# A change to a kernel

A Trainium2 kernel in Tile for eight cores. Each change is traced through the code before it is run; then its result is given, and at the end why.

## The inputs

From the reference program:

~~~python
kernel_name = 'mk_xattn_ffn_d1_seqx_r8_70d7e3'
~~~

The reference program's inputs, by name, type and shape, before any split over the cores:

~~~text
x: bfloat16 [128, 64, 128]
ctx_1024: bfloat16 [128, 64, 128]
L0_xattn_W_diff: bfloat16 [128, 128]
L0_xattn_b_diff: bfloat16 [128]
L0_xattn_ln_g: bfloat16 [128]
L0_xattn_ln_b: bfloat16 [128]
L0_xattn_W1: bfloat16 [512, 128]
L0_xattn_b1: bfloat16 [512]
L0_xattn_W2: bfloat16 [128, 512]
L0_xattn_b2: bfloat16 [128]
L0_ffn_weight: bfloat16 [128, 128]
L0_ffn_bias: bfloat16 [128]
~~~

## The kernel

This version passes the check below.

~~~python
import heapq
import concourse.bass as bass
import concourse.tile as tile
from concourse import mybir
from concourse.libnrt import get_dma_mask_from_physical, logical_to_physical_core_id
from concourse.libnrt import PhysicalAddress
BF = mybir.dt.bfloat16
F32 = mybir.dt.float32
U16 = mybir.dt.uint16
F16 = mybir.dt.float16
ACT = mybir.ActivationFunctionType
ALU = mybir.AluOpType
AX = mybir.AxisListType
POOL = mybir.EngineType.Pool
SP = mybir.EngineType.SP
EPS = 1e-8
LN_EPS = 1e-5
D = 128
SHIFT = 0.5 / 0.499
U_EPS = EPS / 0.499
U_FLOOR = EPS * 2.0 * 128.3
def input_shard_spec():
    c = ("core_a", "core_b", "hbm")
    return {"x": (c, None, None), "ctx_1024": (c, None, None)}
NOSYNC = mybir.DependencyInfo(mybir.DependencyClass.NoSync, mybir.DependencyReason.DATA)
NQ = 4
LAT = {"V": 0.13, "S": 0.15, "T": 0.22, "G": 0.08, "Q": 0.0}
BANKS = 7
LATER = 1.5
WARM_COLS, WARM_US, FILL = 3500, 3.4, 512
class Op:
    def __init__(self, alts, reads, writes, prio):
        self.alts = alts
        self.late, self.early = prio >= 20, prio < 19
        self.quarter, self.bias = (prio % 5 if prio % 1 == 0 else 2), 0.2 * prio
        self.reads, self.writes = reads, writes
        self.banks = {k for k in (*reads, *writes) if k.startswith("ps.")}
        self.deps, self.nexts, self.end = set(), [], None
class Plan:
    def __init__(self):
        self.ops, self.writers, self.users, self.arrive = [], {}, {}, {}
    def add(self, eng, dur, fn, reads=(), writes=(), prio=0.0, after=()):
        return self.either([(eng, dur, fn)], reads, writes, prio, after)
    def either(self, alts, reads=(), writes=(), prio=0.0, after=()):
        op = Op(alts, tuple(reads), tuple(writes), prio)
        for k in op.reads:
            op.deps |= set(self.writers.get(k, ()))
            if k not in self.writers and k not in self.arrive:
                raise KeyError(k)
        for k in op.writes:
            if k in self.users:
                op.deps |= set(self.users[k])
            self.writers.setdefault(k, []).append(op)
        for k in {*op.reads, *op.writes}:
            self.users.setdefault(k, []).append(op)
        op.deps |= set(after)
        op.deps.discard(op)
        op.at = max([self.arrive.get(k, 0.0) for k in op.reads], default=0.0)
        self.ops.append(op)
        return op
    def rank(self):
        for op in reversed(self.ops):
            op.tail = min(a[1] * (0.6 if a[0] == "T" else 1.0) for a in op.alts)
            op.tail += max([o.tail + 0.15 for o in op.nexts], default=0.0)
            op.prio = LATER * op.quarter + op.bias - op.tail
    def simulate(self):
        free = {"V": 2.1, "S": 2.9, "T": 0.8, "G": 2.3}
        held, order, now = set(), [], 0.0
        left = {k: len(v) for k, v in self.users.items()}
        frees, streamed, last = [], [], {}
        for i, op in enumerate(self.ops):
            op.index, op.waits, op.nexts, op.end = i, len(op.deps), [], None
        for op in self.ops:
            for d in op.deps:
                d.nexts.append(op)
        self.rank()
        ready = [op for op in self.ops if not op.waits]
        early = sum(o.early for o in self.ops)
        while ready:
            while frees and frees[0][0] <= now:
                held.discard(heapq.heappop(frees)[1])
            best, soonest = None, None
            for op in ready:
                need = sum(k not in held for k in op.banks)
                if need and len(held) + need > BANKS - (2 if op.late and early else 0):
                    continue
                for alt in op.alts:
                    eng = alt[0]
                    t = max(op.at, free[eng])
                    for d in op.deps:
                        t = max(t, d.end + (LAT[d.eng] if d.eng != eng or eng == "V" else 0.0))
                    for k in op.banks:
                        for e, end in last.get(k, {}).items():
                            if e != eng:
                                t = max(t, end + LAT[e])
                    if t > now + 1e-9:
                        soonest = t if soonest is None else min(soonest, t)
                    elif best is None or (op.prio, op.index, alt[1]) < best[:3]:
                        best = (op.prio, op.index, alt[1], op, alt)
            if best is None and free["T"] <= now:
                while streamed and streamed[0][0] < now - WARM_US:
                    streamed.pop(0)
                if sum(c for _, c in streamed) < WARM_COLS:
                    order.append(None)
                    free["T"] = now + FILL / 2000
                    streamed.append((now, FILL))
                    continue
            if best is None:
                nexts = [t for t in (soonest, frees[0][0] if frees else None) if t is not None]
                if not nexts:
                    raise RuntimeError("no op can start")
                nexts += [free["T"]] if free["T"] > now else []
                now = max(min(nexts), now + 1e-6)
                continue
            op = best[3]
            op.eng, op.dur, op.fn = best[4]
            if op.eng == "T":
                streamed.append((now, op.dur * 1200))
                op.dur *= 0.6
            ready.remove(op)
            for o in op.nexts:
                o.waits -= 1
                if not o.waits:
                    ready.append(o)
            early -= op.early
            op.start, op.end = now, now + op.dur
            free[op.eng] = op.end
            order.append(op)
            for k in {*op.reads, *op.writes}:
                left[k] -= 1
                if k.startswith("ps."):
                    held.add(k)
                    last.setdefault(k, {})[op.eng] = op.end
                    if not left[k]:
                        heapq.heappush(frees, (op.end, k))
        return order
    def run(self, filler):
        for op in self.simulate():
            (op.fn if op else filler)()
def kernel(tc, ins, outs):
    nc = tc.nc
    V, S, G, T = nc.vector, nc.scalar, nc.gpsimd, nc.tensor
    x = ins["x"][:, :, :].rearrange("b s d -> (b s) d").rearrange("(q t p) d -> p q t d", q=NQ, t=2)
    ctx = ins["ctx_1024"][:, :, :].rearrange("b s d -> (b s) d").rearrange("(q t p) d -> p q t d", q=NQ, t=2)
    o4 = outs[0][:, :, :].rearrange("b s d -> (b s) d").rearrange("(r q p j) d -> p q r (j d)", q=NQ, p=128, j=2)
    plan = Plan()
    add, at = plan.add, plan.arrive
    with (
        tc.tile_pool(name="const", bufs=1) as cp,
        tc.tile_pool(name="ps", bufs=BANKS, space=bass.MemoryType.PSUM) as pp,
    ):
        def sb(name, shape, dt=BF):
            return cp.tile(shape, dt, name=name)
        PS = {}
        warm = pp.tile([128, 512], F32, name="warm", tag="warm", bufs=1)
        def bank(name, shape, dt=F32):
            if name not in PS:
                PS[name] = pp.tile(shape, dt, name=name.replace(".", "_"), tag="ps")
            return PS[name]
        every = sb("every", [128, NQ, 8, 256])
        mine = sb("mine", [128, NQ, 256])
        coll = tc.collective(
            replica_groups=[list(range(8))], shared_outs=[every[:]], sems=NQ + 1
        )
        cc = coll.__enter__()
        xs = sb("xs", [128, NQ, 2, D])
        cs = sb("cs", [128, NQ, 2, D])
        wd = sb("wd", [128, D])
        w1 = sb("w1", [128, 4, D])
        w2 = sb("w2", [128, 4, 128])
        wq = sb("wq", [128, D])
        vec = sb("vec", [128, D])
        V.memset(vec[:], 0.0)
        nc.sync.dma_start(out=xs[:, 0], in_=x[:, 0])
        S.dma_start(out=xs[:, 1], in_=x[:, 1])
        nc.sync.dma_start(out=xs[:, 2:4], in_=x[:, 2:4])
        S.dma_start(out=cs[:, 0:2], in_=ctx[:, 0:2])
        nc.sync.dma_start(out=cs[:, 2:4], in_=ctx[:, 2:4])
        nc.sync.dma_start(out=wd[:], in_=ins["L0_xattn_W_diff"][:, :])
        for k, n in enumerate(["L0_xattn_b_diff", "L0_xattn_b2", "L0_xattn_ln_g", "L0_xattn_ln_b", "L0_ffn_bias"]):
            nc.sync.dma_start(out=vec[k : k + 1, :], in_=ins[n][:].unsqueeze(0))
        nc.sync.dma_start(out=vec[5:9, :], in_=ins["L0_xattn_b1"][:].rearrange("(c k) -> c k", k=128))
        nc.sync.dma_start(out=w1[:], in_=ins["L0_xattn_W1"][:, :].rearrange("(c p) d -> p c d", p=128))
        nc.sync.dma_start(out=w2[:], in_=ins["L0_xattn_W2"][:, :].rearrange("o (c k) -> o c k", k=128))
        nc.sync.dma_start(out=wq[:], in_=ins["L0_ffn_weight"][:, :])
        at.update(x0=2.4, x1=2.9, x2=3.5, x3=3.5, c0=4.1, c1=4.1, c2=4.8, c3=4.8)
        at.update(wd=5.0, vec=7.0, w1=8.0, w2=8.5, wq=9.0)
        eye = sb("eye", [128, 384])
        ident = eye[:, 128:256]
        negid = sb("negid", [128, 128])
        cent = sb("cent", [128, 128])
        mean_w = sb("mean_w", [128, 128])
        ii = sb("ii", [128, 64])
        s01 = sb("s01", [128, 1])
        mhalf = sb("mhalf", [128, 2], F32)
        sgn = sb("sgn", [128, 2, 2], F32)
        eps_t = sb("eps_t", [128, 1], F32)
        lsel = sb("lsel", [128, 4, 128])
        lam = [sb(f"lam{h}", [128, 4, 66], F16) for h in range(NQ)]
        order = tc.manual_schedule()
        order.__enter__()
        G.memset(eye[:], 0.0)
        G.affine_select(out=ident[:], in_=ident[:], compare_op=ALU.not_equal, fill=1.0,
                        base=0, pattern=[[-1, 128]], channel_multiplier=1)
        V.memset(mhalf[:], -0.5)
        V.memset(sgn[:, 0], D ** -0.5)
        V.memset(sgn[:, 1], -(D ** -0.5))
        V.memset(eps_t[:], LN_EPS)
        V.memset(mean_w[:], 1.0 / 128)
        for h in range(NQ):
            V.memset(lam[h][:, :, 64:66], 1.0)
        V.tensor_scalar(out=negid[:], in0=ident[:], scalar1=-1.0, scalar2=None, op0=ALU.mult)
        V.tensor_scalar(out=cent[:], in0=ident[:], scalar1=-1.0 / 128, scalar2=None, op0=ALU.add)
        V.tensor_tensor(out=ii[:], in0=ident[:, 0:64], in1=ident[:, 64:128], op=ALU.add)
        V.tensor_tensor(out=s01[:], in0=ident[:, 0:1], in1=ident[:, 1:2], op=ALU.add)
        G.memset(lsel[:], 0.0)
        def bcast(col, n):
            return col.broadcast_to([128, n])
        def rep(row):
            return row.unsqueeze(1).broadcast_to([128, 2, 128])
        def evac(dst, src, reads, writes, prio, cols=256, half=1):
            plan.either([("S", 0.05 + cols / 1200, lambda: S.copy(dst, src())),
                         ("V", 0.065 + cols / (960 * half), lambda: V.tensor_copy(out=dst, in_=src()))], reads, writes, prio)
        def quantize(dst, src, n, name, reads, prio):
            e, s = sb("qe" + name, [128, n]), sb("qs" + name, [128, n])
            a, b = 0.07 + n / 3840, 0.07 + n / 1920
            add("V", a, lambda: V.tensor_scalar(out=e[:].bitcast(U16), in0=src.bitcast(U16), scalar1=0x7F80,
                                                scalar2=None, op0=ALU.bitwise_and), reads, ["qe" + name], prio)
            add("V", a, lambda: V.tensor_scalar(out=e[:], in0=e[:], scalar1=2.0**-6, scalar2=24.0, op0=ALU.max,
                                                op1=ALU.mult), ["qe" + name], ["qf" + name], prio)
            add("V", b, lambda: V.tensor_tensor(out=s[:], in0=src, in1=e[:], op=ALU.add),
                ["qf" + name], ["qs" + name], prio)
            add("V", b, lambda: V.tensor_tensor(out=dst, in0=s[:], in1=e[:], op=ALU.subtract),
                ["qs" + name], ["q" + name], prio)
        vect = sb("vect", [128, 128])
        vecc = sb("vecc", [128, 128])
        colf = sb("colf", [128, 1], F32)
        wdt = sb("wdt", [128, 128])
        w1t = sb("w1t", [128, 4, 128])
        w1g = sb("w1g", [128, 4, 128])
        w2t = sb("w2t", [128, 4, 128])
        wqc = sb("wqc", [128, 128])
        wqq = sb("wqq", [128, 128])
        wqt = sb("wqt", [128, 128])
        gb = sb("gb", [128, 128])
        lnb = sb("lnb", [128, 128])
        xb = sb("xb", [128, NQ, 2, D])
        def weights_a(prio):
            def pe1():
                T.matmul(bank("ps.wd", [128, 128])[:], lhsT=wd[:], rhs=cent[:], start=True, stop=True)
            add("T", 0.11, pe1, ["wd"], ["ps.wd"], prio)
            add("V", 0.2, lambda: V.tensor_copy(out=wdt[:], in_=PS["ps.wd"][:]), ["ps.wd"], ["wdt"], prio)
            def pe2():
                p = bank("ps.vt", [128, 128], BF)
                T.transpose(p[:], vec[:], ident[:])
                p = bank("ps.gl", [128, 256])
                T.matmul(p[:, 0:128], lhsT=bcast(ident[:, 2:3], 128), rhs=vec[:], start=True, stop=True)
                T.matmul(p[:, 128:256], lhsT=bcast(ident[:, 3:4], 128), rhs=vec[:], start=True, stop=True)
            add("T", 0.33, pe2, ["vec"], ["ps.vt", "ps.gl"], prio)
            add("V", 0.2, lambda: V.tensor_copy(out=vect[:], in_=PS["ps.vt"][:]), ["ps.vt"], ["vect"], prio)
            add("S", 0.16, lambda: S.copy(gb[:], PS["ps.gl"][:, 0:128]), ["ps.gl"], ["gb"], prio)
            add("S", 0.16, lambda: S.copy(lnb[:], PS["ps.gl"][:, 128:256]), ["ps.gl"], ["lnb"], prio)
            def pe3():
                T.matmul(bank("ps.vc", [128, 128])[:], lhsT=vect[:], rhs=cent[:], start=True, stop=True)
            add("T", 0.11, pe3, ["vect"], ["ps.vc"], prio)
            add("V", 0.2, lambda: V.tensor_copy(out=vecc[:], in_=PS["ps.vc"][:]), ["ps.vc"], ["vecc"], prio)
            add("V", 0.07, lambda: V.tensor_copy(out=colf[:], in_=vect[:, 2:3]), ["vect"], ["colf"], prio)
            for h in range(NQ):
                add("G", 0.62, lambda h=h: G.tensor_tensor(out=xb[:, h], in0=xs[:, h], in1=rep(lnb[:]), op=ALU.add),
                    ["lnb", f"x{h}"], [f"xb{h}"], prio)
        def weights_b(prio):
            def cpy():
                for c in range(4):
                    G.tensor_copy(out=lsel[:, c, 69 + c : 70 + c], in_=vect[:, 3:4])
            add("G", 0.5, cpy, ["vect"], ["lsel"], prio)
            def pe1():
                p = bank("ps.w1", [128, 4, 128], BF)
                for c in range(4):
                    T.transpose(p[:, c], w1[:, c], ident[:])
            add("T", 0.43, pe1, ["w1"], ["ps.w1"], prio)
            evac(w1t[:], lambda: PS["ps.w1"][:], ["ps.w1"], ["w1t"], prio, 512, 2)
            add("V", 0.26, lambda: V.tensor_scalar(out=w1g[:], in0=w1t[:], scalar1=colf[:], scalar2=None, op0=ALU.mult),
                ["w1t", "colf"], ["w1g"], prio)
            def pe2():
                p = bank("ps.w2", [128, 4, 128])
                for c in range(4):
                    T.matmul(p[:, c], lhsT=w2[:, c], rhs=cent[:], start=True, stop=True)
            add("T", 0.43, pe2, ["w2"], ["ps.w2"], prio)
            evac(w2t[:], lambda: PS["ps.w2"][:], ["ps.w2"], ["w2t"], prio, 512)
            def pe3():
                p = bank("ps.lb", [128, 128])
                for c in range(4):
                    T.matmul(p[:], lhsT=lsel[:, c], rhs=w1t[:, c], start=c == 0, stop=c == 3)
            add("T", 0.43, pe3, ["lsel", "w1t"], ["ps.lb"], prio)
            add("V", 0.2, lambda: V.tensor_copy(out=vec[64:128, :], in_=PS["ps.lb"][64:128, :]),
                ["ps.lb", "ps.vc", "ps.gl"], ["vec2"], prio)
        def weights_c(prio):
            add("V", 0.1, lambda: V.tensor_scalar(out=wqc[:], in0=wq[:], scalar1=448.0, scalar2=-448.0,
                                                  op0=ALU.min, op1=ALU.max), ["wq"], ["wqc"], prio)
            quantize(wqq[:], wqc[:], 128, "w", ["wqc"], prio)
            add("T", 0.11, lambda: T.transpose(bank("ps.wq", [128, 128], BF)[:], wqq[:], ident[:]),
                ["qw"], ["ps.wq"], prio)
            add("V", 0.2, lambda: V.tensor_copy(out=wqt[:], in_=PS["ps.wq"][:]), ["ps.wq"], ["wqt"], prio)
        def rstd(rs, ve, var, reads, name, prio):
            add("V", 0.07, lambda: V.tensor_scalar(out=ve[:], in0=var, scalar1=LN_EPS, scalar2=None, op0=ALU.add),
                reads, ["ve" + name], prio)
            add("G", 0.66, lambda: G.tensor_tensor(out=rs[:], in0=ve[:], in1=mhalf[:], op=ALU.pow),
                ["ve" + name], ["rs" + name], prio)
        def stats_of(src, rs, reads, name, prio):
            st, mv = sb("st" + name, [128, 2, 6], F32), sb("mv" + name, [128, 2, 2], F32)
            ve = sb("ve" + name, [128, 2], F32)
            for j in range(2):
                add("V", 0.2, lambda j=j: V.bn_stats(out=st[:, j], in_=src[:, j]), reads, [f"st{name}{j}"], prio)
            for j in range(2):
                add("V", 0.075, lambda j=j: V.bn_aggr(out=mv[:, j], in_=st[:, j]), [f"st{name}{j}"], [f"mv{name}{j}"], prio)
            rstd(rs, ve, mv[:, :, 1], [f"mv{name}0", f"mv{name}1"], name, prio)
            return mv
        def scale_to(dst, src, mv, rs, name, out, prio):
            nm = sb("nm" + name, [128, 2], F32)
            add("V", 0.07, lambda: V.scalar_tensor_tensor(out=nm[:], in0=mv[:, :, 0], scalar=-1.0, in1=rs[:], op0=ALU.mult,
                                                          op1=ALU.mult), ["rs" + name], ["nm" + name], prio)
            for j in range(2):
                plan.either([
                    ("V", 0.223, lambda j=j: V.tensor_scalar(
                        out=dst[:, j], in0=src[:, j], scalar1=rs[:, j : j + 1], scalar2=nm[:, j : j + 1],
                        op0=ALU.mult, op1=ALU.add)),
                    ("S", 0.39, lambda j=j: S.activation(dst[:, j], src[:, j], ACT.Identity, bias=nm[:, j : j + 1],
                                                         scale=rs[:, j : j + 1])),
                ], ["nm" + name], [f"{out}.{j}"], prio)
        q = [sb(f"q{h}", [128, 2, D]) for h in range(NQ)]
        vt = [sb(f"vt{h}", [128, 256]) for h in range(NQ)]
        vw = [sb(f"vw{h}", [128, 256]) for h in range(NQ)]
        bt = [sb(f"bt{h}", [128, 256]) for h in range(NQ)]
        ht = [sb(f"ht{h}", [128, 256]) for h in range(NQ)]
        tau = [sb(f"tau{h}", [128, 2, 256], F16) for h in range(NQ)]
        set1, set2 = [], []
        def stage_ln(h, prio):
            rs = sb(f"rsx{h}", [128, 2], F32)
            mv = stats_of(xs[:, h], rs, [f"x{h}"], f"x{h}", prio - 5)
            scale_to(q[h], xs[:, h], mv, rs, f"x{h}", f"q{h}", prio)
            def tr(a, src):
                p = bank(f"ps.k{h}", [128, 2, 256], BF)
                for t in range(2):
                    T.transpose(p[:, a, 128 * t : 128 * t + 128], src[:, t], ident[:])
            add("T", 0.22, lambda: tr(1, cs[:, h]), [f"c{h}"], [f"ps.k{h}"], prio)
            evac(vt[h][:], lambda: PS[f"ps.k{h}"][:, 1], [f"ps.k{h}"], [f"vt{h}"], prio + 5, 256, 2)
            add("T", 0.22, lambda: tr(0, q[h]), [f"q{h}.0", f"q{h}.1"], [f"ps.k{h}"], prio)
            set1.append(add("S", 0.48, lambda: S.activation(tau[h][:], PS[f"ps.k{h}"][:], ACT.Tanh),
                            [f"ps.k{h}"], [f"tau{h}"], prio))
            def values():
                p = bank(f"ps.vw{h}", [128, 256])
                for t in range(2):
                    T.matmul(p[:, 128 * t : 128 * t + 128], lhsT=vt[h][:, 128 * t : 128 * t + 128], rhs=wdt[:],
                             start=True, stop=True)
            add("T", 0.22, values, [f"vt{h}", "wdt"], [f"ps.vw{h}"], prio + 5)
            evac(vw[h][:], lambda: PS[f"ps.vw{h}"][:], [f"ps.vw{h}"], [f"vw{h}"], prio + 5)
        def attended(p, h, last):
            for t in range(2):
                cols = slice(128 * t, 128 * t + 128)
                T.matmul(p[:, cols], lhsT=bt[h][:, cols], rhs=vw[h][:, cols], start=False, stop=last and t == 1)
        def stage_attn(h, prio, table):
            def n(s):
                return f"{s}{h}"
            def small(name, shape):
                return sb(n(name), [128] + shape, F32)
            u, lnu = sb(n("u"), [128, 2, 256], F16), sb(n("lnu"), [128, 2, 256], F16)
            add("V", 0.2, lambda: V.tensor_scalar(out=u[:], in0=tau[h][:], scalar1=SHIFT, scalar2=U_FLOOR,
                                                  op0=ALU.add, op1=ALU.max), [n("tau")], [n("u")], prio)
            set2.append(add("S", 0.52, lambda: S.activation(lnu[:], u[:], ACT.Ln), [n("u")], [n("lnu")], prio, [table]))
            add("V", 0.2, lambda: V.tensor_tensor(
                out=lam[h][:, :, 0:64], in0=lnu[:, 0].rearrange("d (b i) -> d b i", i=64),
                in1=lnu[:, 1].rearrange("d (b i) -> d b i", i=64), op=ALU.subtract), [n("lnu")], [n("lam")], prio)
            def scores():
                sc = bank(n("ps.s"), [128, 2, 2, 66])
                for a in range(2):
                    for b in range(4):
                        o = 64 * (b % 2)
                        T.matmul(sc[o : o + 64, a, b // 2, 0:65], lhsT=u[:, a, 64 * b : 64 * b + 64],
                                 rhs=lam[h][:, b, 0:65], start=True, stop=True)
            add("T", 0.5, scores, [n("u"), n("lam")], [n("ps.s")], prio)
            ab, ra, rr = small("ab", [2, 2]), small("ra", [2, 2]), small("rr", [2, 2])
            mn, es, rs = small("mn", [2]), small("es", [2]), small("rs", [2])
            wa, w_ = small("wa", [2, 64]), small("w_", [2, 64])
            add("V", 0.07, lambda: V.tensor_scalar(out=ab[:], in0=PS[n("ps.s")][:, :, :, 64], scalar1=U_EPS, scalar2=None,
                                                   op0=ALU.add), [n("ps.s")], [n("ab")], prio)
            add("V", 0.095, lambda: V.reciprocal(out=ra[:], in_=ab[:]), [n("ab")], [n("ra")], prio)
            add("V", 0.07, lambda: V.tensor_tensor(out=rr[:], in0=ra[:], in1=sgn[:], op=ALU.mult), [n("ra")], [n("rr")], prio)
            for t in range(2):
                plan.either([
                    ("V", 0.2, lambda t=t: V.tensor_scalar(out=wa[:, t], in0=PS[n("ps.s")][:, 0, t, 0:64],
                                                           scalar1=rr[:, 0, t : t + 1], scalar2=None, op0=ALU.mult)),
                    ("S", 0.2, lambda t=t: S.activation(wa[:, t], PS[n("ps.s")][:, 0, t, 0:64], ACT.Copy,
                                                        scale=rr[:, 0, t : t + 1])),
                ], [n("rr"), n("ps.s")], [n("wa") + f".{t}"], prio)
            for t in range(2):
                add("V", 0.2, lambda t=t: V.scalar_tensor_tensor(
                    out=w_[:, t], in0=PS[n("ps.s")][:, 1, t, 0:64], scalar=rr[:, 1, t : t + 1], in1=wa[:, t],
                    op0=ALU.mult, op1=ALU.add), [n("wa") + f".{t}", n("ps.s")], [n("w_") + f".{t}"], prio)
            add("V", 0.2, lambda: V.tensor_reduce(out=mn[:], in_=w_[:], axis=AX.X, op=ALU.min),
                [n("w_") + ".0", n("w_") + ".1"], [n("mn")], prio)
            e, a_ = sb(n("e"), [128, 2, 64]), sb(n("a_"), [128, 2, 64])
            for t in range(2):
                set2.append(add("S", 0.34, lambda t=t: S.activation(
                    e[:, t], w_[:, t], ACT.Exp, bias=mn[:, t : t + 1], scale=-1.0,
                    accum_out=es[:, t : t + 1]), [n("mn")], [n("e") + f".{t}"], prio, [table]))
            ee = [n("e") + ".0", n("e") + ".1"]
            prio += 5
            add("V", 0.08, lambda: V.reciprocal(out=rs[:], in_=es[:]), ee, [n("rs")], prio)
            add("V", 0.2, lambda: V.tensor_tensor(out=a_[:], in0=e[:], in1=rs[:].unsqueeze(2).broadcast_to([128, 2, 64]),
                                                  op=ALU.mult), [*ee, n("rs")], [n("a_")], prio)
            def bmat0():
                T.matmul(bank(n("ps.b"), [128, 256])[:], lhsT=ident[:], rhs=rep(ident[:]), start=True, stop=False)
            def bmat():
                for b in range(4):
                    o, t = 64 * (b % 2), b // 2
                    T.matmul(PS[n("ps.b")][o : o + 64, 128 * t + o : 128 * t + o + 64], lhsT=a_[o : o + 64, t],
                             rhs=negid[o : o + 64, o : o + 64], start=False, stop=b >= 2)
            add("T", 0.22, bmat0, [n("mn")], [n("ps.b")], prio)
            add("T", 0.4, bmat, [n("a_")], [n("ps.b")], prio)
            evac(bt[h][:], lambda: PS[n("ps.b")][:], [n("ps.b")], [n("bt")], prio)
            def ft0():
                p = bank(n("ps.f"), [128, 256])
                T.matmul(p[:], lhsT=ident[:], rhs=q[h][:], start=True, stop=False)
                T.matmul(p[:], lhsT=bcast(ident[:, 0:1], 128), rhs=rep(vecc[:]), start=False, stop=False)
            add("T", 0.43, ft0, [n("a_"), "vecc"], [n("ps.f")], prio)
            add("T", 0.22, lambda: attended(PS[n("ps.f")], h, True), [n("bt"), n("vw")], [n("ps.f")], prio)
            rs = zero_mean_rstd(h, "f", prio)
            hh = sb(n("hh"), [128, 2, 128])
            for j in range(2):
                plan.either([
                    ("V", 0.26, lambda j=j: V.tensor_scalar(out=hh[:, j], in0=PS[n("ps.f")][:, 128 * j : 128 * j + 128],
                                                            scalar1=rs[:, j : j + 1], scalar2=None, op0=ALU.mult)),
                    ("S", 0.25, lambda j=j: S.activation(hh[:, j], PS[n("ps.f")][:, 128 * j : 128 * j + 128], ACT.Copy,
                                                         scale=rs[:, j : j + 1])),
                ], [n("ps.f"), n("rsf")], [n("hh") + f".{j}"], prio)
            def tr():
                p = bank(n("ps.h"), [128, 256], BF)
                for j in range(2):
                    T.transpose(p[:, 128 * j : 128 * j + 128], hh[:, j], ident[:])
            add("T", 0.22, tr, [n("hh") + ".0", n("hh") + ".1"], [n("ps.h")], prio)
            evac(ht[h][:], lambda: PS[n("ps.h")][:], [n("ps.h")], [n("ht")], prio, 256, 2)
        def zero_mean_rstd(h, k, prio):
            name = f"{k}{h}"
            var, ve, rs = sb("var" + name, [128, 2], F32), sb("ve" + name, [128, 2], F32), sb("rs" + name, [128, 2], F32)
            junk = sb("junk" + name, [128, 2, 128])
            for j in range(2):
                add("S", 0.25, lambda j=j: S.activation(
                    junk[:, j], PS["ps." + name][:, 128 * j : 128 * j + 128], ACT.Square, scale=128 ** -0.5,
                    accum_out=var[:, j : j + 1]), ["ps." + name], [f"var{name}.{j}"], prio)
            rstd(rs, ve, var[:], [f"var{name}.0", f"var{name}.1"], name, prio)
            return rs
        def stage_mlp(h, prio, table):
            def n(s):
                return f"{s}{h}"
            g1 = sb(n("g1"), [128, 4, 256])
            for c2 in range(2):
                def pe(c2=c2):
                    p = bank(n(f"ps.g{c2}."), [128, 2, 256])
                    for i in range(2):
                        c = 2 * c2 + i
                        T.matmul(p[:, i], lhsT=vec[:], rhs=bcast(ii[:, 5 + c : 6 + c], 256), start=True, stop=False)
                        T.matmul(p[:, i], lhsT=w1g[:, c], rhs=ht[h][:], start=False, stop=True)
                add("T", 0.86, pe, [n("ht"), "w1g", "vec2"], [n(f"ps.g{c2}.")], prio)
                add("S", 0.48, lambda c2=c2: S.activation(g1[:, 2 * c2 : 2 * c2 + 2], PS[n(f"ps.g{c2}.")][:], ACT.Gelu),
                    [n(f"ps.g{c2}.")], [n(f"g1{c2}.")], prio, [table])
            def po0():
                p = bank(n("ps.o"), [128, 256])
                T.matmul(p[:], lhsT=ident[:], rhs=q[h][:], start=True, stop=False)
                T.matmul(p[:], lhsT=bcast(s01[:], 128), rhs=rep(vecc[:]), start=False, stop=False)
                attended(p, h, False)
            def po1(c2):
                p = PS[n("ps.o")]
                for c in (2 * c2, 2 * c2 + 1):
                    for j in range(2):
                        T.matmul(p[:, 128 * j : 128 * j + 128], lhsT=g1[:, c, 128 * j : 128 * j + 128], rhs=w2t[:, c],
                                 start=False, stop=c == 3 and j == 1)
            add("T", 0.64, po0, [n("g10."), "vecc", n("bt"), n("vw")], [n("ps.o")], prio)
            for c2 in range(2):
                add("T", 0.43, lambda c2=c2: po1(c2), [n(f"g1{c2}."), "w2t"], [n("ps.o")], prio)
            rs = zero_mean_rstd(h, "o", prio)
            t1, x1 = sb(n("t1"), [128, 2, 128]), sb(n("x1"), [128, 2, 128])
            for j in range(2):
                add("V", 0.263, lambda j=j: V.scalar_tensor_tensor(
                    out=t1[:, j], in0=PS[n("ps.o")][:, 128 * j : 128 * j + 128], scalar=rs[:, j : j + 1], in1=gb[:],
                    op0=ALU.mult, op1=ALU.mult), [n("ps.o"), n("rso"), "gb"], [n(f"t1{j}.")], prio)
            plan.either([
                ("V", 0.2, lambda: V.tensor_tensor(out=x1[:], in0=t1[:], in1=xb[:, h], op=ALU.add)),
                ("G", 0.63, lambda: G.tensor_tensor(out=x1[:], in0=t1[:], in1=xb[:, h], op=ALU.add)),
            ], [n("t10."), n("t11."), n("xb")], [n("x1")], prio)
            rsy = sb(n("rsy"), [128, 2], F32)
            mv = stats_of(x1[:], rsy, [n("x1")], n("y"), prio)
            y, yq, yt = sb(n("y"), [128, 2, 128]), sb(n("yq"), [128, 2, 128]), sb(n("yt"), [128, 256])
            scale_to(y, x1, mv, rsy, n("y"), n("y"), prio)
            quantize(yq[:].rearrange("p a b -> p (a b)"), y[:].rearrange("p a b -> p (a b)"), 256, n("y"),
                     [n("y") + ".0", n("y") + ".1"], prio)
            def tr():
                p = bank(n("ps.y"), [128, 256], BF)
                for j in range(2):
                    T.transpose(p[:, 128 * j : 128 * j + 128], yq[:, j], ident[:])
            add("T", 0.22, tr, [n("qy")], [n("ps.y")], prio)
            add("V", 0.2, lambda: V.tensor_scalar(out=yt[:], in0=PS[n("ps.y")][:], scalar1=448.0, scalar2=-448.0,
                                                  op0=ALU.min, op1=ALU.max), [n("ps.y")], [n("yt")], prio)
            def pr0():
                p = bank(n("ps.r"), [128, 256])
                T.matmul(p[:], lhsT=bcast(ident[:, 4:5], 128), rhs=rep(vec[:]), start=True, stop=False)
                for j in range(2):
                    for t in range(2):
                        o = 128 + j - 128 * t
                        T.matmul(p[:, 128 * j : 128 * j + 128], lhsT=eye[:, o : o + 255 : 2], rhs=x1[:, t],
                                 start=False, stop=False)
            def pr1():
                p = PS[n("ps.r")]
                for j in range(2):
                    T.matmul(p[:, 128 * j : 128 * j + 128], lhsT=yt[:, j::2], rhs=wqt[:],
                             start=False, stop=j == 1)
            add("T", 0.64, pr0, [n("qsy"), "vec2"], [n("ps.r")], prio)
            add("T", 0.22, pr1, [n("yt"), "wqt"], [n("ps.r")], prio)
            evac(mine[:, h], lambda: PS[n("ps.r")][:], [n("ps.r")], [n("mine")], prio)
            add("G", 0.4, lambda: gather(h), [n("mine")], [n("sent")], prio)
        def gather(h):
            groups = [(range(1, 5), NQ - 1), (range(5, 8), NQ)] if h == NQ - 1 else [(range(1, 8), h)]
            for arm in tc.SwitchCoreId([POOL, SP], n=128):
                rank = arm.logical % 8
                root = arm.logical - rank
                rp = PhysicalAddress.from_phys(logical_to_physical_core_id(root, 0), node_id=0)
                if rank:
                    [sem] = [k for ranks, k in groups if rank in ranks]
                    cc.remote_dma(
                        every[:, h, rank], mine[:, h], remote_sem=cc.sems[sem],
                        pid=rp.pnc, routing_id=rp.rid,
                        dma_engine_mask=get_dma_mask_from_physical(arm.pa.phys, rp.phys),
                    )
                    continue
                nc.sync.dma_start(out=o4[:, h, 0], in_=mine[:, h])
                for ranks, sem in groups:
                    n = sum(
                        get_dma_mask_from_physical(logical_to_physical_core_id(root + r, 0), rp.phys).bit_count()
                        for r in ranks
                    )
                    slots = slice(ranks[0], ranks[-1] + 1)
                    cc.wait_inc(cc.sems[sem], n, acquire=[every[:, h, slots]])
                    nc.sync.dma_start(out=o4[:, h, slots], in_=every[:, h, slots])
        weights_a(19.5)
        for h in range(NQ):
            stage_ln(h, h)
        to_ln = add("S", 1.28, lambda: S.preload_act_table_set("natural_log_exp_and_others"), prio=NQ, after=set1)
        weights_b(20.5)
        weights_c(21.5)
        add("G", 0.1, lambda: cc.wait_entry_barrier(synchronizes=[every[:]]), prio=20)
        for h in range(NQ):
            stage_attn(h, 10 + h, to_ln)
        to_gelu = add("S", 1.28, lambda: S.preload_act_table_set("gelu_and_others"), prio=20, after=set2)
        for h in range(NQ):
            stage_mlp(h, 20 + h, to_gelu)
        def filler():
            T.matmul(warm[:], lhsT=mean_w[:], rhs=mean_w[:].unsqueeze(1).broadcast_to([128, 4, 128]), start=True, stop=True)
        plan.run(filler)
        order.__exit__(None, None, None)
        coll.__exit__(None, None, None)
~~~

## The check

Each version is built for the chip and then run in the instruction-level simulator with its race detector on. The run must end, and the outputs must be finite and agree with the reference within bounds. A version can fail by a data race, a semaphore race, a deadlock, NaN or inf, wrong values, a read of memory that it has not written, or a refusal by the build. The simulator fills memory that was never written with NaN and refuses most reads of bytes that still belong to an earlier tile. Tile gives a tile its slot at its first write; tiles of one tag take their slots in the order in which the code first writes them, while other ready work may be reordered; a deadlock over slots is found when the kernel is built. The race detector takes semaphore waits and drains, with what follows from them, as order. Queue order serves between TensorE's matmuls and transposes, except in the row-tile case below; on another engine it does not order a compute instruction's write after an earlier compute instruction's read, whatever the distance. It also counts as data races, when nothing orders them, two engines on one PSUM bank and 32-partition quadrant, reads included; two matmuls from different row tiles of one tiling mode into one bank and quadrant; and two Pool instructions in which different Q7 cores both read or both write the same 16 partitions, the cores being counted from each operand's start partition. A wait on an engine's compute instruction covers its earlier compute instructions. Most reads of SBUF or PSUM bytes last written under another tensor's name are refused, padding included.

## Change 1, to the kernel above

~~~diff
--- before.py
+++ after.py
@@ -27,7 +27,7 @@
 LAT = {"V": 0.13, "S": 0.15, "T": 0.22, "G": 0.08, "Q": 0.0}
 BANKS = 7
 LATER = 1.5
-WARM_COLS, WARM_US, FILL = 3500, 3.4, 512
+WARM_COLS, WARM_US, FILL = 3700, 3.6, 512
 class Op:
     def __init__(self, alts, reads, writes, prio):
         self.alts = alts
@@ -140,8 +140,8 @@
 def kernel(tc, ins, outs):
     nc = tc.nc
     V, S, G, T = nc.vector, nc.scalar, nc.gpsimd, nc.tensor
-    x = ins["x"][:, :, :].rearrange("b s d -> (b s) d").rearrange("(q t p) d -> p q t d", q=NQ, t=2)
-    ctx = ins["ctx_1024"][:, :, :].rearrange("b s d -> (b s) d").rearrange("(q t p) d -> p q t d", q=NQ, t=2)
+    x = ins["x"][:, :, :].rearrange("b s d -> (b s) d").rearrange("(q p j) d -> p q j d", q=NQ, j=2)
+    ctx = ins["ctx_1024"][:, :, :].rearrange("b s d -> (b s) d").rearrange("(q p j) d -> p q j d", q=NQ, j=2)
     o4 = outs[0][:, :, :].rearrange("b s d -> (b s) d").rearrange("(r q p j) d -> p q r (j d)", q=NQ, p=128, j=2)
     plan = Plan()
     add, at = plan.add, plan.arrive
@@ -183,10 +183,9 @@
         nc.sync.dma_start(out=w1[:], in_=ins["L0_xattn_W1"][:, :].rearrange("(c p) d -> p c d", p=128))
         nc.sync.dma_start(out=w2[:], in_=ins["L0_xattn_W2"][:, :].rearrange("o (c k) -> o c k", k=128))
         nc.sync.dma_start(out=wq[:], in_=ins["L0_ffn_weight"][:, :])
-        at.update(x0=2.4, x1=2.9, x2=3.5, x3=3.5, c0=4.1, c1=4.1, c2=4.8, c3=4.8)
+        at.update(x0=2.25, x1=2.7, x2=3.1, x3=3.1, c0=3.6, c1=3.6, c2=4.0, c3=4.0)
         at.update(wd=5.0, vec=7.0, w1=8.0, w2=8.5, wq=9.0)
-        eye = sb("eye", [128, 384])
-        ident = eye[:, 128:256]
+        ident = sb("ident", [128, 128])
         negid = sb("negid", [128, 128])
         cent = sb("cent", [128, 128])
         mean_w = sb("mean_w", [128, 128])
@@ -199,7 +198,7 @@
         lam = [sb(f"lam{h}", [128, 4, 66], F16) for h in range(NQ)]
         order = tc.manual_schedule()
         order.__enter__()
-        G.memset(eye[:], 0.0)
+        G.memset(ident[:], 0.0)
         G.affine_select(out=ident[:], in_=ident[:], compare_op=ALU.not_equal, fill=1.0,
                         base=0, pattern=[[-1, 128]], channel_multiplier=1)
         V.memset(mhalf[:], -0.5)
@@ -345,19 +344,22 @@
             add("T", 0.22, lambda: tr(1, cs[:, h]), [f"c{h}"], [f"ps.k{h}"], prio)
             evac(vt[h][:], lambda: PS[f"ps.k{h}"][:, 1], [f"ps.k{h}"], [f"vt{h}"], prio + 5, 256, 2)
             add("T", 0.22, lambda: tr(0, q[h]), [f"q{h}.0", f"q{h}.1"], [f"ps.k{h}"], prio)
-            set1.append(add("S", 0.48, lambda: S.activation(tau[h][:], PS[f"ps.k{h}"][:], ACT.Tanh),
+            set1.append(add("S", 0.48, lambda: S.activation(
+                tau[h][:].rearrange("d a (p j) -> d a j p", j=2),
+                PS[f"ps.k{h}"][:].rearrange("d a (j p) -> d a j p", j=2), ACT.Tanh),
                             [f"ps.k{h}"], [f"tau{h}"], prio))
             def values():
                 p = bank(f"ps.vw{h}", [128, 256])
                 for t in range(2):
-                    T.matmul(p[:, 128 * t : 128 * t + 128], lhsT=vt[h][:, 128 * t : 128 * t + 128], rhs=wdt[:],
+                    T.matmul(p[:, 128 * t : 128 * t + 128], lhsT=vt[h][:].rearrange("d (j p) -> d p j", j=2)[:, 64 * t : 64 * t + 64], rhs=wdt[:],
                              start=True, stop=True)
             add("T", 0.22, values, [f"vt{h}", "wdt"], [f"ps.vw{h}"], prio + 5)
             evac(vw[h][:], lambda: PS[f"ps.vw{h}"][:], [f"ps.vw{h}"], [f"vw{h}"], prio + 5)
         def attended(p, h, last):
-            for t in range(2):
-                cols = slice(128 * t, 128 * t + 128)
-                T.matmul(p[:, cols], lhsT=bt[h][:, cols], rhs=vw[h][:, cols], start=False, stop=last and t == 1)
+            for j in range(2):
+                for t in range(2):
+                    T.matmul(p[64 * t : 64 * t + 64, 128 * j : 128 * j + 128], lhsT=bt[h][:, 128 * t + j : 128 * t + 128 : 2],
+                             rhs=vw[h][:, 128 * t : 128 * t + 128], start=False, stop=last and j == 1)
         def stage_attn(h, prio, table):
             def n(s):
                 return f"{s}{h}"
@@ -416,14 +418,14 @@
                     T.matmul(PS[n("ps.b")][o : o + 64, 128 * t + o : 128 * t + o + 64], lhsT=a_[o : o + 64, t],
                              rhs=negid[o : o + 64, o : o + 64], start=False, stop=b >= 2)
             add("T", 0.22, bmat0, [n("mn")], [n("ps.b")], prio)
-            add("T", 0.4, bmat, [n("a_")], [n("ps.b")], prio)
+            add("T", 0.2, bmat, [n("a_")], [n("ps.b")], prio)
             evac(bt[h][:], lambda: PS[n("ps.b")][:], [n("ps.b")], [n("bt")], prio)
             def ft0():
                 p = bank(n("ps.f"), [128, 256])
                 T.matmul(p[:], lhsT=ident[:], rhs=q[h][:], start=True, stop=False)
                 T.matmul(p[:], lhsT=bcast(ident[:, 0:1], 128), rhs=rep(vecc[:]), start=False, stop=False)
             add("T", 0.43, ft0, [n("a_"), "vecc"], [n("ps.f")], prio)
-            add("T", 0.22, lambda: attended(PS[n("ps.f")], h, True), [n("bt"), n("vw")], [n("ps.f")], prio)
+            add("T", 0.43, lambda: attended(PS[n("ps.f")], h, True), [n("bt"), n("vw")], [n("ps.f")], prio)
             rs = zero_mean_rstd(h, "f", prio)
             hh = sb(n("hh"), [128, 2, 128])
             for j in range(2):
@@ -474,7 +476,7 @@
                     for j in range(2):
                         T.matmul(p[:, 128 * j : 128 * j + 128], lhsT=g1[:, c, 128 * j : 128 * j + 128], rhs=w2t[:, c],
                                  start=False, stop=c == 3 and j == 1)
-            add("T", 0.64, po0, [n("g10."), "vecc", n("bt"), n("vw")], [n("ps.o")], prio)
+            add("T", 0.86, po0, [n("g10."), "vecc", n("bt"), n("vw")], [n("ps.o")], prio)
             for c2 in range(2):
                 add("T", 0.43, lambda c2=c2: po1(c2), [n(f"g1{c2}."), "w2t"], [n("ps.o")], prio)
             rs = zero_mean_rstd(h, "o", prio)
@@ -503,17 +505,13 @@
             def pr0():
                 p = bank(n("ps.r"), [128, 256])
                 T.matmul(p[:], lhsT=bcast(ident[:, 4:5], 128), rhs=rep(vec[:]), start=True, stop=False)
-                for j in range(2):
-                    for t in range(2):
-                        o = 128 + j - 128 * t
-                        T.matmul(p[:, 128 * j : 128 * j + 128], lhsT=eye[:, o : o + 255 : 2], rhs=x1[:, t],
-                                 start=False, stop=False)
+                T.matmul(p[:], lhsT=ident[:], rhs=x1[:], start=False, stop=False)
             def pr1():
                 p = PS[n("ps.r")]
                 for j in range(2):
-                    T.matmul(p[:, 128 * j : 128 * j + 128], lhsT=yt[:, j::2], rhs=wqt[:],
+                    T.matmul(p[:, 128 * j : 128 * j + 128], lhsT=yt[:, 128 * j : 128 * j + 128], rhs=wqt[:],
                              start=False, stop=j == 1)
-            add("T", 0.64, pr0, [n("qsy"), "vec2"], [n("ps.r")], prio)
+            add("T", 0.43, pr0, [n("qsy"), "vec2"], [n("ps.r")], prio)
             add("T", 0.22, pr1, [n("yt"), "wqt"], [n("ps.r")], prio)
             evac(mine[:, h], lambda: PS[n("ps.r")][:], [n("ps.r")], [n("mine")], prio)
             add("G", 0.4, lambda: gather(h), [n("mine")], [n("sent")], prio)
~~~

### Trace

1. The hunks in order:
 - Filler constants become `3700, 3.6`; they shape the fillers and the emission order.
 - `x` and `ctx` views: partition p, slot j now hold row 256q+2p+j.
 - Arrival times `x0..c3` are lowered.
 - `eye` [128,384] is dropped and `ident` becomes its own [128,128] tile.
 - The G memset goes to `ident`.
 - Tanh goes through rearranged views of `tau` and `ps.k`.
 - `values()` uses a three-dimensional `lhsT` view of `vt`.
 - `attended()` runs four matmuls into half-partition outputs of `ps.f` and `ps.o`.
 - Planned durations change for `bmat`, `attended`, `po0` and `pr0`.
 - `pr0` becomes one identity matmul.
 - `pr1` takes contiguous columns of `yt`.
 - No semaphore and no PSUM tag is touched.

2. Loads. `"(q p j) d -> p q j d"` with q=4 and j=2 gives p=128 for 1024 rows, the same count as before. `xs[:, 0]` is [128,2,128], as is `x[:, 0]`. For q=0: partition 0 holds rows 0 and 1, partition 64 rows 128 and 129, partition 127 rows 254 and 255. All of `xs` and `cs` is still written by the same five DMAs.

3. `ident`. Does anything else still read `eye`? The only readers were the slice and `pr0`, and both are changed. `G.memset(ident[:], 0.0)` writes all 128 columns before `affine_select` reads them. The pattern `[[-1, 128]]` covers 128 columns, so the diagonal is the same. Uses such as `ident[:, 4:5]` and `rep(ident[:])` index a tile in place of a slice, with the same shapes. SBUF shrinks by 512 bytes per partition.

4. Transposes into `ps.k`. `p[:, a, 128*t : 128*t+128]` receives slot t, so column 128j+p holds row 2p+j. Tanh reads `"d a (j p) -> d a j p"`, column 128j+p, and writes `"d a (p j) -> d a j p"`, column 2p+j. For j=0, p=0 column 0 goes to 0; for j=1, p=0 column 128 goes to 1; for j=1, p=127 column 255 goes to 255. So `tau` is in natural row order and fully written. The operand has a partition plus three free dimensions, within the four the Trainium skill (SBUF page) describes, and the fp16 output lies in SBUF, so the PSUM narrow-write rule does not apply. `u`, `lnu`, `lam` and `scores` then work on 64-row blocks of natural order, as before.

5. `values()`. `vt` copies `ps.k[:, 1]`, order 128j+p. The view `"d (j p) -> d p j"` sliced `[:, 64t:64t+64]` is [128,64,2], steps 1 and 128. Flattened, element 2m+j is row 2(64t+m)+j = 128t+2m+j. For t=0 elements 0, 1, 2 are columns 0, 128, 1, which are rows 0, 1, 2; for t=1 the last element is column 255, row 255. So the 128 output partitions are natural local rows, and `vw` column block t matches. Is a three-dimensional stationary operand legal? Every step stays inside a partition and the count is 128. Moving operands such as `rep(vecc[:])` already have this rank, and the FP8 form of the stationary operand is three-dimensional too. Whether the builder wants a two-dimensional `lhsT` is not printed; nothing shown forbids it.

6. `bmat` is unchanged apart from its planned time. `bt[key, 128t+query]` is in natural local order: `lhsT=a_[o:o+64, t]` puts keys on output partitions, and `negid` places queries on columns. `bmat0` adds `rep(ident[:])`, the same order.

7. `attended()`. For (j=0,t=0) `lhsT` is `bt` columns 0,2,...,126, 64 of them, output `p[0:64, 0:128]`; for (0,1) columns 128,130,...,254 to `p[64:128, 0:128]`; for (1,1) columns 129,...,255 to `p[64:128, 128:256]`. Column 128t+2m+j is row 2(64t+m)+j, to land on partition 64t+m, slot j: exactly that. The keys on the contraction side match `vw[:, 128t:128t+128]`. `bt[..., 128t+j : 128t+128 : 2]` with j=1 covers 129..255, still 64 elements.

8. Is the accumulation intact? `ft0` starts with `start=True` over all 128 partitions and 256 columns, setting the bits in all four quadrants. The four matmuls use `start=False` and add. `po0` starts the same way. The stop flag at j==1 for both t has no effect on the bits by the Trainium skill's PSUM page. `bmat` likewise stops at b=2 and then adds at b=3 on other partitions.

9. Do the half outputs conflict? Each contracts 128 rows, so there is one row tile with column tiles at 0 and 64, on disjoint quadrants. `scores` has the same geometry, K=128 with `sc[o:o+64,...]`. The fault condition is different row tiles, and there are none here.

10. Residuals. `q[h]`, `xb` and `x1` carry [p, j, d], and `ps.f` and `ps.o` carry partition p, block j, so `rhs=q[h][:]` agrees. `hh` is transposed to `ht` column 128j+p; the MLP acts per column, and `po1` takes `g1[:, c, 128j:128j+128]` back to partition p. Consistent.

11. Output. `pr0` adds `x1[p, j]` to `ps.r[p, 128j:]`, using `ident` only. `pr1` uses `yt[:, 128j:128j+128]`, which the transpose of `yq[:, j]` filled with columns p. So `mine[p, (j d)]` is row 2p+j, and `o4` is `"(r q p j) d -> p q r (j d)"`, which stores it there. The old `j::2` reshuffle is rightly gone, since the input load now does it.

12. Could the altered plan run out of banks? `simulate` admits an op that needs a new bank only with `len(held)+need <= BANKS`, late ops at 5 while early ops remain. `ps.gl` and `ps.vc` are held until `vec2`, which leaves five for the early chain; its banks drain through Tanh, `evac`, `hh` and the `ps.s` readers. A bank is released in the plan after its last user is emitted, so a new tile's first write follows all users of some earlier tile in code order. No cyclic wait is visible. The filler loop ends, since eight fillers of 512 exceed 3700 columns, taking about 2.05 of 3.6 µs.

13. Could reordering break a read? Arrival times only steer the plan; Tile's dependencies cover the DMA reads. The barrier op has no dependencies and stays far ahead of `gather`, which sits behind the whole chain. The `mine`/`sent` keys and semaphore counts are unaltered.

14. Weighing: the permutation is consistent from load through `tau`, `vw`, `attended` and output. The riskiest new access is the stationary view in `values()`, closed for values by 128t+2m+j; only an unseen builder check on its rank stands against it. The forecast is a pass.

Verdict before the run: it passes the check (chance of passing: 88 in 100).

### Result

The version was refused by the build.

~~~text
AssertionError: matmul: the stationary operand (lhsT) lowers to [[256, 128], [1, 64], [128, 2]], which must be a [K, M] pattern with exactly one free dimension (got 3 dims including the partition dim); slice or rearrange lhsT so its free dims merge (the compiler back end: "RHS AP can only have one free dimension")
~~~

## Trying a fix

The builder wants `lhsT` as [K, M] with one free dimension. In `values()` the changed `lhsT` views `vt[h]`, stored as column 128j+p, as `"d (j p) -> d p j"` and slices 64 values of p. Its dimensions are therefore [256, 128] for the partitions, [1, 64] for p and [128, 2] for j. A free step of 1 with count 64 followed by a step of 128 cannot merge. Step 5 named this open point but judged it harmless. A repair must keep rows 128t to 128t+127 in natural order as the 128 stationary columns, with one step. The evacuation into `vt` can permute instead: column 128j+p goes to 2p+j, as for `tau`, and `values()` takes a contiguous slice again. `values()` is the only reader of `vt`. The stepped `bt` slice in `attended()` already has one free dimension.

~~~diff
--- before.py
+++ after.py
@@ -343,5 +343,7 @@
                     T.transpose(p[:, a, 128 * t : 128 * t + 128], src[:, t], ident[:])
             add("T", 0.22, lambda: tr(1, cs[:, h]), [f"c{h}"], [f"ps.k{h}"], prio)
-            evac(vt[h][:], lambda: PS[f"ps.k{h}"][:, 1], [f"ps.k{h}"], [f"vt{h}"], prio + 5, 256, 2)
+            evac(vt[h][:].rearrange("d (p j) -> d j p", j=2),
+                 lambda: PS[f"ps.k{h}"][:, 1].rearrange("d (j p) -> d j p", j=2),
+                 [f"ps.k{h}"], [f"vt{h}"], prio + 5, 256, 2)
             add("T", 0.22, lambda: tr(0, q[h]), [f"q{h}.0", f"q{h}.1"], [f"ps.k{h}"], prio)
             set1.append(add("S", 0.48, lambda: S.activation(
@@ -352,5 +354,5 @@
                 p = bank(f"ps.vw{h}", [128, 256])
                 for t in range(2):
-                    T.matmul(p[:, 128 * t : 128 * t + 128], lhsT=vt[h][:].rearrange("d (j p) -> d p j", j=2)[:, 64 * t : 64 * t + 64], rhs=wdt[:],
+                    T.matmul(p[:, 128 * t : 128 * t + 128], lhsT=vt[h][:, 128 * t : 128 * t + 128], rhs=wdt[:],
                              start=True, stop=True)
             add("T", 0.22, values, [f"vt{h}", "wdt"], [f"ps.vw{h}"], prio + 5)
~~~

The slice of `vt` now has step 1 and count 128, so it meets the builder's rule, and column 128t+2m+j holds the row that the old view meant. The copy has matching [128, 2, 128] sides, covers all 256 columns and writes bf16 to SBUF. No tile, bank or count is added. The remaining risk is a fault hidden behind this refusal, such as the rank of the Tanh views or the half outputs of `attended()`; both look sound. Chance of passing: 88 in 100.

The patched version passed the check.

The run confirms that the builder accepts both views in the evacuation and the contiguous `lhsT`, and that values and order pass; the patched version was not run on a chip. The patch cures the fault and adds no wait. It gives up the permuted read in `values()`: `vt` is now written with step 2. The planned cost in that `evac` call still has `half=2`, chosen for the plain copy. The printed code shows no other place to mend.

## Why change 1 failed

Two free dimensions merge only when the outer step equals the inner step times the inner count. In the refused view the inner extent is 128 × 2 = 256 and the outer step is 1, so the element order 0, 128, 1, 129 has no single stride. That `lhsT` may have exactly one free dimension is the builder's rule, known from the message. Before the change `values()` was safe because it took 128 adjacent columns of `vt`.

On a chip. The build refuses this version, so no program exists and nothing reaches a chip.

The trace in hindsight. Step 5 reached the place and asked the right question, "Is a three-dimensional stationary operand legal?", then closed it wrongly. It argued that "Moving operands such as `rep(vecc[:])` already have this rank", but those stand as `rhs`, a different operand. It also borrowed the FP8 form, which the Trainium skill's TensorE page ties to an explicit `perf_mode` that this matmul does not set. Its "nothing shown forbids it" treated silence as permission.

The printed code gave a warning: every other `lhsT`, such as `bt[h][:, 128 * t + j : 128 * t + 128 : 2]` or `bcast(...)`, has one free step. The same page times the load of the stationary operand by its column count, and for the fast weight load it speaks of one step between columns. Step 14 named this view as riskiest yet forecast a pass.

The "code order" of step 12 is the order in which `simulate` emits the ops. The step did not work that order out by hand, so its "No cyclic wait is visible" was not shown. The patched version built and passed, so no deadlock over slots lay behind the refusal there.

To carry over. When a rearranged view becomes a matmul's `lhsT`, write its [step, count] pairs and test whether the free dimensions merge into one. A multi-dimensional `rhs` in the same kernel says nothing about `lhsT`.
